# A change to a kernel

A Trainium2 kernel in Tile for eight cores. Each change is traced through the code before it is run; then its result is given, and at the end why.

## The inputs

From the reference program:

~~~python
kernel_name = 'mk_xattn_seq_d2_seqx_r4_65101f'
~~~

The reference program's inputs, by name, type and shape, before any split over the cores:

~~~text
x: bfloat16 [32, 128, 1024]
ctx_4096: bfloat16 [32, 128, 1024]
mask_Bx1x4096_ff1: bfloat16 [32, 1, 1024]
L0_xattn_W_in: bfloat16 [384, 128]
L0_xattn_b_in: bfloat16 [384]
L0_xattn_W_out: bfloat16 [128, 128]
L0_xattn_b_out: bfloat16 [128]
L1_xattn_W1: bfloat16 [6, 6]
L1_xattn_g1: bfloat16 [6]
L1_xattn_b1: bfloat16 [6]
L1_xattn_W2: bfloat16 [3, 6]
L1_xattn_g2: bfloat16 [3]
L1_xattn_b2: bfloat16 [3]
L1_xattn_W3: bfloat16 [1, 3]
L1_xattn_g3: bfloat16 [1]
L1_xattn_b3: bfloat16 [1]
~~~

## The kernel

This version passes the check below.

~~~python
import numpy as np
from concourse import mybir
from concourse.kernels.custom_comms.operand import get_peer_info
from concourse.libnrt import ArmIdentity
DT = mybir.dt
F32, BF16, F16, U16, I32 = DT.float32, DT.bfloat16, DT.float16, DT.uint16, DT.int32
ALU = mybir.AluOpType
ACT = mybir.ActivationFunctionType
AX = mybir.AxisListType
NCORE = 8
NB = 4
C = 128
T = 1024
NT = 8
K = 30
NSEG = 32
EPS = 1e-5
TINY = 1e-20
NEG = -1e9
GROUPS = [list(range(NCORE))]
def input_shard_spec():
    ax = ("core_a", "core_b", "hbm")
    return {
        "x": (ax, None, None),
        "ctx_4096": (ax, None, None),
        "mask_Bx1x4096_ff1": (ax, None, None),
    }
def kernel(tc, ins, outs):
    nc = tc.nc
    V, S, G, PE, SY = nc.vector, nc.scalar, nc.gpsimd, nc.tensor, nc.sync
    x_d, ctx_d, mask_d = ins["x"], ins["ctx_4096"], ins["mask_Bx1x4096_ff1"]
    out_d = outs[0]
    ident_np = np.eye(128, dtype=np.float32)
    p = np.arange(128)
    u = np.arange(144)
    sel_np = np.zeros((128, 3, 144), np.float32)
    for c in range(3):
        sel_np[:, c, :] = (u[None, :] == (16 * (p // 16) + 16)[:, None]) & (p % 16 == c)[:, None]
    nege_np = np.zeros((128, 3, K), np.float32)
    for c in range(3):
        nege_np[c, c, :] = -1.0
    const_np = np.concatenate([ident_np, sel_np.reshape(128, -1), nege_np.reshape(128, -1)], axis=1)
    ident_dram = nc.inline_tensor(ident_np, name="c_ident")
    const_dram = nc.inline_tensor(const_np, name="c_const")
    with (
        tc.sbuf_pool(name="const", bufs=1) as cp,
        tc.sbuf_pool(name="keep", bufs=1) as kp,
    ):
        ip_cm = tc.sbuf_pool(name="inp", bufs=1)
        ip = ip_cm.__enter__()
        top = kp.tile([128, NB * NT, 32], F32, name="top")
        h1s = kp.tile([128, 6, NB * 240], F32, name="h1s")
        xTs = kp.tile([128, NB, 32, 128], BF16, name="xTs")
        cnt = kp.tile([128, NB * NT], F32, name="cnt")
        stf = kp.tile([128, 3, NB, 6], F32, name="stf")
        crs = kp.tile([128, 3, NB], F32, name="crs")
        xn = kp.tile([128, NB, T], BF16, name="xn")
        attp = kp.tile([128, NB * 256], BF16, name="attp")
        def order(one, after):
            if one is not None:
                tc.add_manual_dep(one.ins, after.ins.name,
                                  mybir.DependencyInfo(mybir.DependencyClass.NoSync,
                                                       mybir.DependencyReason.SCHED_ONLY), reason="issue order")
        mhalf = ip.tile([128, 128], BF16, name="mhalf")
        V.memset(mhalf[:], -0.5)
        ctxb = ip.tile([128, NB, T], BF16, name="ctxb")
        for h in range(2):
            (SY, S)[h].dma_start(out=ctxb[:, 0, h * 512:(h + 1) * 512], in_=ctx_d[0, :, h * 512:(h + 1) * 512])
        table = ip.tile([128, NB, T], BF16, name="table")
        V.memset(table[:], 0.0)
        keys = []
        for i in range(3):
            kt = ip.tile([128, T], I32, name=f"key{i}")
            G.iota(kt[:], [[1, T]], base=0, channel_multiplier=0)
            keys.append(kt)
        constb = cp.tile([128, 128 + 3 * 144 + 3 * K], BF16, name="constb")
        G.dma_start(out=constb[:], in_=const_dram[:, :])
        ident = constb[:, 0:128]
        def sel(c, n):
            o = 128 + c * 144 + 16 - n
            return constb[:, o:o + 128]
        def nege(c):
            o = 128 + 3 * 144 + c * K
            return constb[0:3, o:o + K]
        winb = ip.tile([128, 3, 128], BF16, name="winb")
        SY.dma_start(out=winb[:], in_=ins["L0_xattn_W_in"][:, :].rearrange("(a o) c -> o a c", a=3))
        woutb = ip.tile([128, 128], BF16, name="woutb")
        SY.dma_start(out=woutb[:], in_=ins["L0_xattn_W_out"][:, :])
        brow = ip.tile([1, 512], BF16, name="brow")
        SY.dma_start(out=brow[0:1, 0:384], in_=ins["L0_xattn_b_in"][:].unsqueeze(0))
        SY.dma_start(out=brow[0:1, 384:512], in_=ins["L0_xattn_b_out"][:].unsqueeze(0))
        maskrow = ip.tile([1, NB * T], BF16, name="maskrow")
        SY.dma_start(out=maskrow[:], in_=mask_d[:, :, :].rearrange("b o t -> o (b t)"))
        SY.dma_start(out=ctxb[:, 1, :], in_=ctx_d[1, :, :])
        for g in range(8):
            SY.dma_start(
                out=table[16 * g:16 * g + 3, :, :],
                in_=ctx_d[:, 0:3, :].rearrange("b c t -> c b t"),
            )
        identf = ip.tile([128, 128], F32, name="identf")
        SY.dma_start(out=identf[:], in_=ident_dram[:, :])
        prm_row = ip.tile([1, 80], BF16, name="prm_row")
        offs = {}
        o = 0
        for nm in ("W1", "g1", "b1", "W2", "g2", "b2", "W3", "g3", "b3"):
            d = ins["L1_xattn_" + nm]
            fl = d[:, :].flatten() if len(d.shape) == 2 else d[:]
            n = fl.shape[0]
            SY.dma_start(out=prm_row[0:1, o:o + n], in_=fl.unsqueeze(0))
            offs[nm] = o
            o += n
        for b in range(2, NB):
            SY.dma_start(out=ctxb[:, b, :], in_=ctx_d[b, :, :])
        ones_f = cp.tile([128, 128], F32, name="ones_f")
        V.memset(ones_f[:], 1.0 / 128.0)
        ones_b = cp.tile([1, 128], BF16, name="ones_b")
        V.memset(ones_b[:], 1.0)
        mhalf_t = cp.tile([128, 1], F32, name="mhalf_t")
        V.memset(mhalf_t[:], -0.5)
        prm = cp.tile([128, 80], F32, name="prm")
        wT = ip.tile([128, 4, 128], BF16, name="wT")
        wpad = ip.tile([128, 2, 2, 128], BF16, name="wpad")
        bcol = ip.tile([128, 5], F32, name="bcol")
        bvb = ip.tile([128, 1], BF16, name="bvb")
        bhl = ip.tile([1, 2, 128], BF16, name="bhl")
        bpad = ip.tile([1, 4, 128], BF16, name="bpad")
        e17 = ip.tile([1, 128], BF16, name="e17")
        maskcol = ip.tile([128, NB * 8], F32, name="maskcol")
        w1p = ip.tile([128, 6, 3], F32, name="w1p")
        rs = ip.tile([128, 6], F32, name="rs")
        wid1 = [ip.tile([128, 6, 128], F32 if c == 0 else F16, name=f"wid1_{c}") for c in range(3)]
        wid2 = cp.tile([128, 21, 128], BF16, name="wid2")
        V.memset(wpad[:], 0.0)
        V.memset(bpad[:], 0.0)
        V.memset(e17[:], 0.0)
        V.memset(e17[0:1, :].rearrange("p (j d) -> p j d", j=4)[:, :, 17:18], 1.0)
        bp = bpad[:].rearrange("p a (j d) -> p a j d", j=4)
        V.tensor_scalar(bp[:, 0:2, :, 0:16], brow[0:1, 0:128].rearrange("p (a j d) -> p a j d", a=2, j=4),
                        0.25, None, op0=ALU.mult)
        V.memset(bp[:, 0:2, :, 17:18], 1.0)
        V.tensor_copy(bp[:, 2:4, :, 0:16], brow[0:1, 128:256].rearrange("p (a j d) -> p a j d", a=2, j=4))
        V.memset(bp[:, 2:4, :, 16:17], 1.0)
        w1q = ip.tile([128, 6, 6], F32, name="w1q")
        def setup(psp):
            wt = psp.tile([128, 4, 128], BF16, name="m")
            for a in range(3):
                PE.transpose(wt[:, a, :], winb[:, a, :], ident)
            PE.transpose(wt[:, 3, :], woutb[:], ident)
            V.tensor_copy(wT[:], wt[:])
            for a in range(2):
                V.tensor_scalar(
                    wpad[:, a, :, :].rearrange("p g (j d) -> p g j d", j=4)[:, :, :, 0:16],
                    wT[:, a, :].rearrange("p (g j d) -> p g j d", g=2, j=4),
                    0.25 if a == 0 else 1.0, None, op0=ALU.mult)
            bc = psp.tile([128, 512], F32, name="m")
            for a in range(4):
                PE.matmul(bc[:, a:a + 1], bpad[0:1, a, :], ones_b[0:1, 0:1], start=True, stop=True)
            PE.matmul(bc[:, 4:5], brow[0:1, 256:384], ones_b[0:1, 0:1], start=True, stop=True)
            for i in range(NB * 8):
                PE.matmul(bc[:, 8 + i:9 + i], maskrow[0:1, i * 128:(i + 1) * 128], ones_b[0:1, 0:1],
                          start=True, stop=True)
            V.tensor_copy(bcol[:], bc[:, 0:5])
            V.tensor_copy(bvb[:], bc[:, 4:5])
            V.tensor_copy(maskcol[:], bc[:, 8:8 + NB * 8])
            bo = psp.tile([1, 128], F32, name="m")
            PE.matmul(bo[:], bvb[:], wT[:, 3, :], start=True, stop=False)
            PE.matmul(bo[:], ones_b[0:1, 0:1], brow[0:1, 384:512], start=False, stop=True)
            V.tensor_copy(bhl[:, 0, :], bo[:])
            V.tensor_tensor(bhl[:, 1, :], bo[:], bhl[:, 0, :], op=ALU.subtract)
            pr = psp.tile([128, 80], F32, name="m")
            PE.matmul(pr[:, 0:o], ones_b[:], prm_row[:, 0:o], start=True, stop=True)
            V.tensor_copy(prm[:, 0:o], pr[:, 0:o])
            w1v = prm[:, offs["W1"]:offs["W1"] + 36].rearrange("p (j c) -> p j c", j=6)
            V.tensor_reduce(rs[:], w1v[:, :, 3:6], axis=AX.X, op=ALU.add)
            V.tensor_tensor(w1p[:], w1v[:, :, 0:3], w1v[:, :, 3:6], op=ALU.add)
            V.tensor_scalar(rs[:], rs[:], 1.0 / 3.0, None, op0=ALU.mult)
            V.tensor_tensor(w1p[:], w1p[:], rs[:].unsqueeze(2).to_broadcast([128, 6, 3]), op=ALU.subtract)
            V.tensor_scalar(w1p[:, :, 1:3], w1p[:, :, 1:3], 2.0, None, op0=ALU.mult)
            V.tensor_tensor(w1q[:, :, 0:3], w1p[:], w1p[:], op=ALU.mult)
            for i, (c, d) in enumerate(((0, 1), (0, 2), (1, 2))):
                V.scalar_tensor_tensor(w1q[:, :, 3 + i], w1p[:, :, c], 2.0, w1p[:, :, d], op0=ALU.mult, op1=ALU.mult)
        def diagonals():
            for c in range(3):
                for j in range(6):
                    yield G.tensor_scalar(wid1[c][:, j, :], identf[:], w1p[:, j, c:c + 1], None, op0=ALU.mult)
            for i, nm in [(i, "W2") for i in range(18)] + [(i, "W3") for i in range(3)]:
                yield G.tensor_scalar(wid2[:, (18 if nm == "W3" else 0) + i, :], ident,
                                      prm[:, offs[nm] + i:offs[nm] + i + 1], None, op0=ALU.mult)
        def exchange(nm, mine, n, pool):
            every = pool.tile([128, NCORE, n], F32, name="ev_" + nm)
            with tc.collective(replica_groups=GROUPS, shared_outs=[every[:]], sems=1) as cc:
                (recv,) = cc.sems
                inc = cc.remote_dma_broadcast_einops(every[:], mine, remote_sem=recv, repeat="R p f -> S p R f")
                cc.wait_inc(recv, inc, acquire=[every[:]])
            return every
        def total(nm, every, n, pool):
            tot = pool.tile([128, n], F32, name="tot_" + nm)
            V.tensor_reduce(tot[:], every[:].rearrange("p r f -> p f r"), axis=AX.X, op=ALU.add)
            return tot
        pows = {}
        def affine(nm, mean, e2, n, pool, goff, boff):
            var = pool.tile([128, n], F32, name="var_" + nm)
            V.tensor_tensor(var[:], mean, mean, op=ALU.mult)
            V.tensor_tensor(var[:], e2, var[:], op=ALU.subtract)
            V.tensor_scalar(var[:], var[:], 0.0, EPS, op0=ALU.max, op1=ALU.add)
            a = pool.tile([128, n], F32, name="a_" + nm)
            bb = pool.tile([128, n], F32, name="bb_" + nm)
            pows[nm] = G.tensor_tensor(a[:], var[:], mhalf_t[:].to_broadcast([128, n]), op=ALU.pow)
            V.tensor_tensor(a[:], a[:], prm[:, goff:goff + n], op=ALU.mult)
            V.tensor_tensor(bb[:], mean, a[:], op=ALU.mult)
            V.tensor_tensor(bb[:], prm[:, boff:boff + n], bb[:], op=ALU.subtract)
            return a, bb
        def bn_send(nm, mv, n, pool, psp):
            mine = pool.tile([128, 2, n], F32, name="mine_" + nm)
            V.tensor_copy(mine[:, 0, :], mv[:, :, 0])
            V.tensor_tensor(mine[:, 1, :], mv[:, :, 0], mv[:, :, 0], op=ALU.mult)
            V.tensor_tensor(mine[:, 1, :], mine[:, 1, :], mv[:, :, 1], op=ALU.add)
            ps = psp.tile([128, 2 * n], F32, name="bnp")
            PE.matmul(ps[:], ones_f[:], mine[:].rearrange("p a n -> p (a n)"), start=True, stop=True)
            snd = pool.tile([128, 2 * n], F32, name="snd_" + nm)
            V.tensor_scalar(snd[:], ps[:], 1.0 / NCORE, None, op0=ALU.mult)
            return exchange(nm, snd[:], 2 * n, pool)
        def bn_coef(nm, every, n, pool, goff, boff):
            tot = total(nm, every, 2 * n, pool)
            return affine(nm, tot[:, 0:n], tot[:, n:2 * n], n, pool, goff, boff)
        def bn_moments(mom, psp, tag):
            mvf = kp.tile([128, 3, 2], F32, name="mvf")
            for c in range(3):
                V.bn_aggr(mvf[:, c, :], stf[:, c])
            V.tensor_copy(mom[:, 0:3], mvf[:, :, 0])
            V.tensor_tensor(mom[:, 3:6], mvf[:, :, 0], mvf[:, :, 0], op=ALU.mult)
            V.tensor_tensor(mom[:, 3:6], mom[:, 3:6], mvf[:, :, 1], op=ALU.add)
            V.tensor_reduce(mom[:, 6:9], crs[:], axis=AX.X, op=ALU.add)
            V.tensor_scalar(mom[:, 6:9], mom[:, 6:9], 1.0 / (NB * 240), None, op0=ALU.mult)
            ps = psp.tile([128, 9], F32, name=tag)
            PE.matmul(ps[:], ones_f[:], mom[:], start=True, stop=True)
            snd = kp.tile([128, 9], F32, name="snd_1")
            V.tensor_scalar(snd[:], ps[:], 1.0 / NCORE, None, op0=ALU.mult)
            return exchange("b1", snd[:], 9, kp)
        def bn1_finish(every):
            tot = total("b1", every, 9, kp)
            pm = kp.tile([128, 6, 3], F32, name="pm1")
            pe = kp.tile([128, 6, 6], F32, name="pe1")
            mean = kp.tile([128, 6], F32, name="mean1")
            e2 = kp.tile([128, 6], F32, name="e21")
            V.tensor_tensor(pm[:], w1p[:], tot[:, 0:3].unsqueeze(1).to_broadcast([128, 6, 3]), op=ALU.mult)
            V.tensor_tensor(pe[:], w1q[:], tot[:, 3:9].unsqueeze(1).to_broadcast([128, 6, 6]), op=ALU.mult)
            V.tensor_reduce(mean[:], pm[:], axis=AX.X, op=ALU.add)
            V.tensor_reduce(e2[:], pe[:], axis=AX.X, op=ALU.add)
            return affine("b1", mean[:], e2[:], 6, kp, offs["g1"], offs["b1"])
        def flip(b, xs, bank):
            for h4 in range(2):
                ps = bank()
                for hh in range(4):
                    for q in range(4):
                        l = q * 8 + h4 * 4 + hh
                        PE.matmul(ps[32 * q:32 * q + 32, hh, :], xn[:, b, l::32], ident,
                                  start=True, stop=True, tile_position=(0, 32 * q))
                S.activation(xs[:, h4 * 4:h4 * 4 + 4, :], ps[:], ACT.Copy)
            for q in range(4):
                for j in range(4):
                    SY.dma_start(out=xTs[32 * j:32 * j + 32, b, q * 8:q * 8 + 8, :],
                                 in_=xs[32 * q:32 * q + 32, :, :])
        with (
            tc.sbuf_pool(name="w1", bufs=1) as wp1,
            tc.sbuf_pool(name="w2", bufs=2) as wp,
            tc.sbuf_pool(name="w3", bufs=3) as wp3,
            tc.psum_pool(name="psc", bufs=4) as psc,
            tc.psum_pool(name="psm", bufs=2) as psm,
            tc.psum_pool(name="psa", bufs=2) as psa,
        ):
            sqs, xbs, gts = {}, {}, {}
            def preload(which, after):
                one = S.preload_act_table_set(which)
                order(one, after)
            wsel = wp1.tile([96, 128], BF16, name="wsel")
            V.memset(wsel[:], 0.0)
            for i in range(3):
                V.memset(wsel[32 * i:32 * i + 1, :], 1.0)
            nm = wp1.tile([128, 4, 2, 128], BF16, name="nm")
            V.memset(nm[:], 0.0)
            vas = [wp1.tile([128, 4, 8, 17], BF16, name=f"va{i}") for i in range(2)]
            for va in vas:
                V.memset(va[:, :, :, 16:17], 1.0)
            def prep(b):
                xb = wp.tile([128, T], BF16, name="xb")
                SY.dma_start(out=xb[:], in_=x_d[b, :, :])
                xbs[b] = xb
                norms(b)
            def norms(b):
                sq = wp1.tile([128, T], F32, name="sq")
                hi = wp.tile([128, T], BF16, name="sqhi")
                lo = wp.tile([128, T], BF16, name="sqlo")
                S.activation(hi[:], ctxb[:, b, :], ACT.Square)
                S.activation(sq[:], ctxb[:, b, :], ACT.Square)
                (V if b == 0 else G).tensor_tensor(lo[:], sq[:], hi[:], op=ALU.subtract)
                if b == 0:
                    sqs[b] = [(mhalf[:], hi), (mhalf[:], lo)]
                    return
                parts = wp.tile([96, T], BF16, name="parts")
                nsq = wp1.tile([128, T], F32, name="sq")
                for h in range(2):
                    sl = slice(h * 512, (h + 1) * 512)
                    ps = psm.tile([128, 512], F32, name="m")
                    PE.matmul(ps[:], mhalf[:], hi[:, sl], start=True, stop=False)
                    PE.matmul(ps[:], mhalf[:], lo[:, sl], start=False, stop=True)
                    S.activation(parts[:, sl], ps[0:96, :], ACT.Copy)
                    S.activation(nsq[0:96, sl], ps[0:96, :], ACT.Copy)
                for i in (1, 2):
                    r = slice(0, 96 - 32 * i)
                    G.tensor_tensor(nsq[r, :], nsq[r, :], parts[r, :], op=ALU.subtract)
                    S.activation(parts[r, :], nsq[r, :], ACT.Copy)
                sqs[b] = [(wsel[:], parts)]
            def score(Ti):
                b, t = divmod(Ti, NT)
                lhs = ctxb[:, b, t * 128:(t + 1) * 128]
                pss = []
                for h in range(2):
                    ps = psc.tile([128, 512], F32, name="sc")
                    sl = slice(h * 512, (h + 1) * 512)
                    for i, (w, rows) in enumerate(sqs[b]):
                        PE.matmul(ps[:], w, rows[:, sl], start=(i == 0), stop=False)
                    PE.matmul(ps[:], lhs, ctxb[:, b, sl], start=False, stop=True)
                    pss.append(ps)
                return pss
            def make_keys(Ti, pss):
                kh = keys[Ti % 3][:].bitcast(F16)[:, 1::2]
                nb_ = wp3.tile([128, 1], F32, name="nb_")
                m8 = wp3.tile([128, 8], F32, name="m8")
                V.max(m8[:], pss[0][:, 0::4])
                V.tensor_scalar(nb_[:], m8[:, 3:4], -1.0, 2.0 ** -13, op0=ALU.mult, op1=ALU.add)
                for h in range(2):
                    S.activation(kh[:, h * 512:(h + 1) * 512], pss[h][:], ACT.Identity, bias=nb_[:])
            tail_of = {}
            def bulk(Ti, side=None):
                kf = keys[Ti % 3][:].bitcast(F32)
                cand = wp3.tile([128, 264], F32, name="cand")
                cv = cand[:, 8:264].rearrange("p (r s) -> p r s", r=8)
                for j in range(NSEG):
                    tail_of[Ti] = V.max(cv[:, :, j], kf[:, j::NSEG])
                    if side is not None and j % 4 == 1:
                        next(side, None)
                return cand
            def merge(Ti, cand):
                V.max(cand[:, 0:8], cand[:, 8 + 96:264])
                yield
                cur = cand[:, 0:104]
                for r in range(4):
                    tp = top[:, Ti, 8 * r:8 * r + 8]
                    V.max(tp, cur)
                    if r < 3:
                        yield
                        V.match_replace(cur, tp, cur, -3.0e38)
                        yield
            def check(Ti):
                junk = wp1.tile([128, T], BF16, name="junk")
                S.activation(junk[:], keys[Ti % 3][:].bitcast(F32), ACT.Sign, bias=top[:, Ti, K - 1:K], scale=-1.0,
                             accum_out=cnt[:, Ti:Ti + 1])
            def full_select(Ti):
                kc = wp1.tile([128, T], F32, name="sq")
                V.tensor_copy(kc[:], keys[Ti % 3][:].bitcast(F32))
                for r in range(4):
                    tp = top[:, Ti, 8 * r:8 * r + 8]
                    V.max(tp, kc[:])
                    if r < 3:
                        V.match_replace(kc[:], tp, kc[:], -3.0e38)
            def redo(b):
                norms(b)
                for t in range(NT):
                    make_keys(b * NT + t, score(b * NT + t))
                    full_select(b * NT + t)
                    if t % 2:
                        gather(b, t // 2)
                for _ in features(b, f3t):
                    pass
                if b < NB - 1:
                    layer1(b, f3)
            def gather(b, c4):
                if c4 == 0:
                    gts[b] = wp1.tile([128, 4, 960], BF16, name="gt")
                idx = wp.tile([128, 2, K], U16, name="idx")
                T0 = b * NT + 2 * c4
                G.tensor_copy(idx[:], top[:, T0:T0 + 2, :].bitcast(U16)[:, :, 0:2 * K:2])
                G.indirect_copy(
                    gts[b][:, c4, :],
                    table[:, b, :],
                    idx[:].rearrange("p a k -> p (a k)"),
                    i_know_this_is_slow=True)
            def relative(b, c, plane, p0, p1):
                gv = gts[b][:].rearrange("p c (i n) -> p c i n", n=16)
                for n in range(16):
                    PE.matmul(plane[:, p0 * 60:p1 * 60], sel(c, n), gv[:, p0:p1, :, n], start=(n == 0), stop=False)
                for t in range(2 * p0, 2 * p1):
                    PE.matmul(plane[:, t * K:(t + 1) * K], ctxb[0:3, b, t * 128:(t + 1) * 128], nege(c),
                              start=False, stop=(t == 2 * p1 - 1))
            def features(b, out=None):
                last = b == NB - 1 or out is not None
                f1 = lambda nm, k=1, dt=F32: wp1.tile([128, k, 240], dt, name=nm)
                xyz = f1("xyz", 3)
                sqr = f1("sqr", 3)
                def take(c, plane):
                    S.activation(sqr[:, c, :], plane, ACT.Square)
                    return S.activation(xyz[:, c, :], plane, ACT.Copy)
                if last:
                    pa = psc.tile([128, 512], F32, name="sc")
                    pb_ = psc.tile([128, 512], F32, name="sc")
                    planes = [pa[:, 0:240], pa[:, 240:480], pb_[:, 0:240]]
                    for c in range(3):
                        relative(b, c, planes[c], 0, 3)
                    yield
                    for c in range(3):
                        relative(b, c, planes[c], 3, 4)
                    for c in range(3):
                        one = S.activation(sqr[:, c, :], planes[c], ACT.Square)
                    preload("sqrt_and_others", one)
                    for c in range(3):
                        S.activation(xyz[:, c, :], planes[c], ACT.Copy)
                else:
                    for c in range(3):
                        pl = psm.tile([128, 240], F32, name="m")
                        relative(b, c, pl[:], 0, 4)
                        taken = take(c, pl[:])
                        yield
                s2 = f1("s2", 2)
                X = V if last else G
                X.tensor_tensor(s2[:, 1, :], sqr[:, 0, :], sqr[:, 1, :], op=ALU.add)
                X.tensor_tensor(s2[:, 0, :], s2[:, 1, :], sqr[:, 2, :], op=ALU.add)
                sc = f1("scl", 2)
                X.tensor_scalar(sc[:], s2[:], TINY, None, op0=ALU.max)
                rt = f1("rt", 2) if out is None else out[0]
                if last:
                    S.activation(rt[:], sc[:], ACT.Sqrt)
                else:
                    preload("natural_log_exp_and_others", taken)
                    S.activation(sc[:], sc[:], ACT.Ln)
                    S.activation(rt[:], sc[:], ACT.Exp, scale=0.5)
                    yield
                yz = f1("yz", 2)
                xp = f1("xp")
                V.scalar_tensor_tensor(yz[:, 0, :], s2[:, 0, :], TINY, xyz[:, 2, :], op0=ALU.is_ge, op1=ALU.mult)
                V.scalar_tensor_tensor(yz[:, 1, :], s2[:, 1, :], TINY, xyz[:, 1, :], op0=ALU.is_ge, op1=ALU.mult)
                V.scalar_tensor_tensor(xp[:, 0, :], s2[:, 1, :], TINY, xyz[:, 0, :], op0=ALU.is_ge, op1=ALU.mult)
                ax = f1("ax")
                S.activation(ax[:], xp[:], ACT.Abs)
                den = f1("sqr", 3)
                X.tensor_tensor(den[:, 0, :], rt[:, 0, :], rt[:, 1, :], op=ALU.add)
                X.tensor_tensor(den[:, 1, :], rt[:, 1, :], ax[:, 0, :], op=ALU.add)
                rd = f1("scl", 2)
                if last:
                    V.reciprocal(rd[:], den[:, 0:2, :])
                else:
                    S.activation(rd[:], den[:, 0:2, :], ACT.Ln)
                    S.activation(rd[:], rd[:], ACT.Exp, scale=-1.0)
                aa = f1("aa", 2, F16) if out is None else out[1]
                (V if last else G).tensor_tensor(rd[:], yz[:], rd[:], op=ALU.mult)
                S.activation(aa[:], rd[:], ACT.Arctan)
                ge = f1("ge", 1, DT.int32)
                V.tensor_scalar(ge[:], xp[:], 0.0, None, op0=ALU.is_ge)
                hs = f1("hs")
                V.tensor_scalar(hs[:, 0, :], yz[:, 1, :], 0.0, 0.5, op0=ALU.is_ge, op1=ALU.subtract)
                if not last:
                    yield
                ph = f1("ph", 1, F16) if out is None else out[2]
                V.scalar_tensor_tensor(ph[:, 0, :], hs[:, 0, :], float(np.pi), aa[:, 1, :], op0=ALU.mult,
                                       op1=ALU.subtract)
                V.copy_predicated(ph[:, 0, :], ge[:, 0, :], aa[:, 1, :])
                fp = [rt[:, 0, :], aa[:, 0, :], ph[:, 0, :]]
                for c in range(3):
                    V.bn_stats(stf[:, c, b, :], fp[c])
                for i, (c, d) in enumerate(((0, 1), (0, 2), (1, 2))):
                    V.scalar_tensor_tensor(xyz[:, i, :], fp[c], 1.0, fp[d], op0=ALU.mult, op1=ALU.mult,
                                           accum_out=crs[:, i, b:b + 1])
                if last:
                    if out is None:
                        f3.extend(fp)
                        f3t.extend((rt, aa, ph))
                    return
                yield
                layer1(b, fp)
            def layer1(b, fp):
                for jj in range(3):
                    hp = psm.tile([128, 2, 240], F32, name="m")
                    for j2 in range(2):
                        for c in range(3):
                            PE.matmul(hp[:, j2, :], wid1[c][:, 2 * jj + j2, :], fp[c],
                                      start=(c == 0), stop=(c == 2))
                    S.activation(h1s[:, 2 * jj:2 * jj + 2, b * 240:(b + 1) * 240], hp[:], ACT.Copy)
            halves = {}
            def attention(b, hf):
                if hf == 0:
                    zs = wp1.tile([128, T], F32, name="zs")
                    zst = wp.tile([128, 2, 6], F32, name="zst")
                    nrow = wp1.tile([1, T], BF16, name="nrow")
                    G.tensor_scalar(nrow[:], maskrow[0:1, b * T:(b + 1) * T], 0.0, NEG, op0=ALU.is_le, op1=ALU.mult)
                    halves[b] = zs, zst, nrow
                zs, zst, nrow = halves[b]
                tok = slice(hf * 512, (hf + 1) * 512)
                gl = slice(b * T + hf * 512, b * T + hf * 512 + 512)
                cx = ctxb[:, b, tok]
                qT = wp1.tile([128, 2, 512], BF16, name="qT")
                kT = wp1.tile([128, 2, 512], BF16, name="kT")
                q2T = wp1.tile([128, 2, 512], BF16, name="q2T")
                for g in range(2):
                    ps = psm.tile([128, 512], F32, name="m")
                    PE.matmul(ps[:], wpad[:, 0, g, :], cx, start=True, stop=True)
                    S.activation(qT[:, g, :], ps[:], ACT.Identity, bias=bcol[:, g:g + 1])
                    ps = psm.tile([128, 512], F32, name="m")
                    PE.matmul(ps[:], wpad[:, 1, g, :], cx, start=True, stop=False)
                    PE.matmul(ps[:], e17[:], nrow[0:1, tok], start=False, stop=True)
                    S.activation(kT[:, g, :], ps[:], ACT.Identity, bias=bcol[:, 2 + g:3 + g])
                va = vas[hf]
                ps = psm.tile([128, 4, 128], F32, name="m")
                for pr_ in range(4):
                    PE.matmul(ps[:, pr_, :], ctxb[:, b, hf * 512 + pr_ * 128:hf * 512 + (pr_ + 1) * 128],
                              wT[:, 2, :], start=True, stop=True)
                S.activation(va[:, :, :, 0:16], ps[:].rearrange("p a (h d) -> p a h d", h=8), ACT.Copy)
                def tiles(lhs, rhs, j):
                    dst = psa.tile([128, 4, 2, 64], F32, name="att")
                    r = slice(32 * j, 32 * j + 32)
                    for pr_ in range(4):
                        for g in range(2):
                            for c2 in range(2):
                                cs = slice(pr_ * 128 + c2 * 64, pr_ * 128 + c2 * 64 + 64)
                                PE.matmul(dst[64 * c2:64 * c2 + 64, pr_, g, :], lhs[r, g, cs], rhs[r, g, cs],
                                          start=True, stop=True, tile_position=(32 * j, 64 * c2))
                    return dst
                yield
                for j in range(4):
                    sj = tiles(qT, kT, j)
                    V.tensor_reduce(nm[:, :, :, 32 * j + 16], sj[:], axis=AX.X, op=ALU.max, negate=True)
                for g in range(2):
                    ps = psm.tile([128, 512], F32, name="m")
                    PE.matmul(ps[:], wpad[:, 0, g, :], cx, start=True, stop=False)
                    for pr_ in range(4):
                        PE.matmul(ps[:, pr_ * 128:(pr_ + 1) * 128], nm[:, pr_, g, :], ident,
                                  start=False, stop=(pr_ == 3))
                    S.activation(q2T[:, g, :], ps[:], ACT.Identity, bias=bcol[:, g:g + 1])
                yield
                pT = wp1.tile([128, 4, 4, 2, 64], BF16, name="pT")
                for j in range(4):
                    tj = tiles(kT, q2T, j)
                    S.activation(pT[:, j], tj[:], ACT.Exp)
                on = wp.tile([128, 4, 8, 16], BF16, name="on")
                obs = []
                for p2 in range(2):
                    ob = psa.tile([128, 512], F32, name="att")[:, 0:272].rearrange("p (a h d) -> p a h d", a=2, h=8)
                    for pi in range(2):
                        pr_ = 2 * p2 + pi
                        for h in range(8):
                            for c2 in range(2):
                                r = slice(64 * c2, 64 * c2 + 64)
                                PE.matmul(ob[r, pi, h, :], pT[r, h % 4, pr_, h // 4, :], va[r, pr_, h, :],
                                          start=True, stop=True, tile_position=(64 * c2, 64 * c2))
                    obs.append(ob)
                yield
                yield
                for p2 in range(2):
                    ob = obs[p2]
                    rc = wp.tile([128, 2, 8, 1], F32, name="rc")
                    V.tensor_scalar(rc[:], ob[:, :, :, 16:17], 1e-30, None, op0=ALU.max)
                    V.reciprocal(rc[:], rc[:])
                    mc = maskcol[:, b * 8 + hf * 4 + 2 * p2:b * 8 + hf * 4 + 2 * p2 + 2]
                    V.tensor_tensor(rc[:, :, :, 0], rc[:, :, :, 0], mc.unsqueeze(2).to_broadcast([128, 2, 8]),
                                    op=ALU.mult)
                    V.tensor_tensor(on[:, 2 * p2:2 * p2 + 2], ob[:, :, :, 0:16],
                                    rc[:].to_broadcast([128, 2, 8, 16]), op=ALU.mult)
                op_ = psm.tile([128, 512], BF16, name="m")
                for pr_ in range(4):
                    PE.transpose(op_[:, pr_ * 128:(pr_ + 1) * 128], on[:, pr_].rearrange("p h d -> p (h d)"),
                                 ident)
                oT = wp.tile([128, 512], BF16, name="oT")
                S.activation(oT[:], op_[:], ACT.Copy)
                zp = psm.tile([128, 512], F32, name="m")
                PE.matmul(zp[:], wT[:, 3, :], oT[:], start=True, stop=False)
                PE.matmul(zp[:], bhl[0:1, 0, :], maskrow[0:1, gl], start=False, stop=False)
                PE.matmul(zp[:], bhl[0:1, 1, :], maskrow[0:1, gl], start=False, stop=False)
                PE.matmul(zp[:], ident, xbs[b][:, tok], start=False, stop=True)
                S.activation(zs[:, tok], zp[:], ACT.Copy)
                yield
                V.bn_stats(zst[:, hf, :], zs[:, tok])
                if hf == 0:
                    return
                mv = wp.tile([128, 2], F32, name="mv")
                V.bn_aggr(mv[:], zst[:])
                ve = wp.tile([128, 1], F32, name="ve")
                rstd = wp.tile([128, 1], F32, name="rstd")
                nmr = wp.tile([128, 1], F32, name="nmr")
                G.tensor_scalar(ve[:], mv[:, 1:2], EPS, None, op0=ALU.add)
                G.tensor_tensor(rstd[:], ve[:], mhalf_t[:], op=ALU.pow)
                G.tensor_tensor(nmr[:], mv[:, 0:1], rstd[:], op=ALU.mult)
                G.tensor_scalar(nmr[:], nmr[:], -1.0, None, op0=ALU.mult)
                S.activation(xn[:, b, :], zs[:], ACT.Identity, bias=nmr[:], scale=rstd[:])
                if b == NB - 1:
                    return
                yield
                flip(b, wp.tile([128, 8, 128], BF16, name="xs"), lambda: psm.tile([128, 4, 128], F32, name="m"))
            prep(0)
            make_keys(0, score(0))
            make_keys(1, score(1))
            ready = {2: score(2)}
            setup(psm)
            att = []
            feat = []
            diags = diagonals()
            f3, f3t = [], []
            cands = {}
            def advance(gens):
                for gen in list(gens):
                    if next(gen, "end") == "end":
                        gens.remove(gen)
            for Ti in range(NB * NT):
                b, t = divmod(Ti, NT)
                if t % 4 == 0:
                    att.append(attention(b, t // 4))
                if Ti + 3 < NB * NT:
                    ready[Ti + 3] = score(Ti + 3)
                cands[Ti] = bulk(Ti, merge(Ti - 1, cands.pop(Ti - 1)) if Ti else None)
                if Ti:
                    check(Ti - 1)
                if Ti + 2 in ready:
                    make_keys(Ti + 2, ready.pop(Ti + 2))
                if Ti and t % 2 == 0:
                    gather((Ti - 1) // NT, (Ti - 1) % NT // 2)
                if Ti and t == 0:
                    feat.append(features(b - 1))
                for _ in range(3 if Ti < 7 else 1):
                    order(next(diags, None), tail_of[Ti])
                if t == 2 and b + 1 < NB:
                    prep(b + 1)
                if Ti == NB * NT - 1:
                    for _ in merge(Ti, cands.pop(Ti)):
                        pass
                    gather(NB - 1, 3)
                    check(Ti)
                    fl = features(NB - 1)
                    next(fl)
                    break
                advance(att)
                advance(feat)
            for _ in fl:
                pass
            flag = kp.tile([128, NB], F32, name="flag")
            flagi = kp.tile([1, NB + 1], I32, name="flagi")
            V.tensor_scalar(cnt[:], cnt[:], 965.0, None, op0=ALU.not_equal)
            V.tensor_reduce(flag[:], cnt[:].rearrange("p (b t) -> p b t", b=NB), axis=AX.X, op=ALU.max)
            fps = psm.tile([128, 2 * NB], F32, name="m")
            PE.matmul(fps[:, 0:NB], ones_f[:], flag[:], start=True, stop=True)
            V.tensor_scalar(flagi[:, 0:NB], fps[0:1, 0:NB], 0.0, None, op0=ALU.is_gt)
            V.tensor_reduce(flagi[:, NB:NB + 1], flagi[:, 0:NB], axis=AX.X, op=ALU.max)
            bound = dict(min_val=0, max_val=1, skip_runtime_bounds_check_because="a comparison's result")
            with tc.If(nc.values_load(flagi[0:1, NB:NB + 1], **bound)):
                for b in range(NB - 1):
                    with tc.If(nc.values_load(flagi[0:1, b:b + 1], **bound)):
                        redo(b)
                redo(NB - 1)
            mom = kp.tile([128, 9], F32, name="mom")
            send1 = bn_moments(mom, psm, "m")
            for gen in att:
                for _ in gen:
                    pass
            layer1(NB - 1, f3)
            a1, c1 = bn1_finish(send1)
            tc.no_sync_barrier()
        ip_cm.__exit__(None, None, None)
        COLS = NB * 240
        NCOL = NB * 256
        NQ, QC = 4, 64
        with (
            tc.sbuf_pool(name="p2", bufs=1) as q1,
        ):
            hb = h1s[:].rearrange("p j c -> p (j c)").bitcast(BF16)
            home = {a.logical: a.pa for a in (ArmIdentity(k, n=128) for k in range(128))}
            chip = {a: [home[a + r] for r in range(NCORE)] for a in home if a % NCORE == 0}
            ki = top[:].rearrange("p t k -> p (t k)").bitcast(I32)
            codes = {}
            code3 = (q1.tile([128, 256], I32, name="ci"), q1.tile([128, 256], BF16, name="cbf"),
                     q1.tile([128, 256], BF16, name="cpp"))
            rcvs = [q1.tile([128, NCORE * T], BF16, name=f"rcv{i}") for i in range(2)]
            bds = [q1.tile([128, 128, QC], BF16, name=f"bd{i}") for i in range(3)]
            for bd in bds[:2]:
                G.memset(bd[:], 0.0)
            nbd = [0]
            spreads = []
            def onehot_hi(b, pool):
                cb = slice(b * 256, (b + 1) * 256)
                ci, cbf, cpp = code3
                ohhi = pool.tile([128, 32, 256], BF16, name="ohhi")
                V.tensor_scalar(ci[:], ki[:, cb], 5, 31, op0=ALU.logical_shift_right, op1=ALU.bitwise_and)
                V.tensor_copy(cbf[:], ci[:])
                V.transpose(cpp[:], cbf[:])
                for j in range(32):
                    V.tensor_scalar(ohhi[:, j, :], cpp[:], float(j), None, op0=ALU.is_equal)
                return ohhi
            def onehot_lo(b):
                cb = slice(b * 256, (b + 1) * 256)
                ci, cbf, cpp = code3
                ohlo = q1.tile([128, NQ, 32, QC], BF16, name="ohlo")
                V.tensor_scalar(ci[:], ki[:, cb], 31, None, op0=ALU.bitwise_and)
                V.tensor_copy(cbf[:], ci[:])
                V.transpose(cpp[:], cbf[:])
                for j in range(32):
                    V.tensor_scalar(ohlo[:, :, j, :], cpp[:].rearrange("p (a c) -> p a c", a=NQ), float(j), None,
                                    op0=ALU.is_equal)
                return ohlo
            def scale(b, ohhi):
                for qt in range(NQ):
                    cq = slice(qt * QC, (qt + 1) * QC)
                    V.tensor_tensor(ohhi[:, :, cq], ohhi[:, :, cq],
                                    attp[:, b * 256 + qt * QC:b * 256 + (qt + 1) * QC].unsqueeze(1).to_broadcast(
                                        [128, 32, QC]), op=ALU.mult)
            def spread(ohlo, qt, two=True):
                bd = bds[nbd[0] % 3]
                nbd[0] += 1
                for q in range(4):
                    r = slice(32 * q, 32 * q + 32)
                    spreads.append((G if two and q % 2 else SY).dma_start(out=bd[r, r, :], in_=ohlo[r, qt, :, :]))
                return bd
            with tc.sbuf_pool(name="mlp", bufs=1) as mp, tc.sbuf_pool(name="mlp2", bufs=2) as mp2, \
                    tc.psum_pool(name="psb", bufs=1) as pb:
                g1 = [attp[:, 0:COLS]] + [hb[:, j * 2 * COLS:j * 2 * COLS + COLS] for j in range(5)]
                g2 = [hb[:, (2 * i + 1) * COLS:(2 * i + 2) * COLS] for i in range(3)]
                for j in range(6):
                    S.activation(g1[j], h1s[:, j, :], ACT.Identity, bias=c1[:, j:j + 1], scale=a1[:, j:j + 1])
                    V.scalar_tensor_tensor(g1[j], g1[j], 0.2, g1[j], op0=ALU.mult, op1=ALU.max)
                st2 = mp.tile([128, 3, 2, 6], F32, name="st2")
                h2 = [[pb.tile([128, 480], F32, name=f"h2_{i}_{s}") for s in range(2)] for i in range(3)]
                for j in range(6):
                    for i in range(3):
                        for s in range(2):
                            PE.matmul(h2[i][s][:], wid2[:, i * 6 + j, :], g1[j][:, s * 480:(s + 1) * 480],
                                      start=(j == 0), stop=(j == 5))
                            if j == 5:
                                V.bn_stats(st2[:, i, s, :], h2[i][s][:])
                mv2 = mp.tile([128, 3, 2], F32, name="mv2")
                for i in range(3):
                    V.bn_aggr(mv2[:, i, :], st2[:, i])
                every2 = bn_send("b2", mv2, 3, mp, pb)
                codes[0] = onehot_hi(0, q1)
                attbs = [mp.tile([128, NT, 32], BF16, name=f"attb{i}") for i in range(2)]
                for attb in attbs:
                    V.memset(attb[:], 0.0)
                flip(NB - 1, mp.tile([128, 8, 128], BF16, name="xs"),
                     lambda: pb.tile([128, 4, 128], F32, name="xps"))
                tc.no_sync_barrier()
                S.preload_act_table_set("exp_and_others")
                a2, c2_ = bn_coef("b2", every2, 3, mp, offs["g2"], offs["b2"])
                for i in range(3):
                    for s in range(2):
                        gs = g2[i][:, s * 480:(s + 1) * 480]
                        S.activation(gs, h2[i][s][:], ACT.Identity, bias=c2_[:, i:i + 1], scale=a2[:, i:i + 1])
                        V.scalar_tensor_tensor(gs, gs, 0.2, gs, op0=ALU.mult, op1=ALU.max)
                st3 = mp.tile([128, 1, 2, 6], F32, name="st3")
                h3 = h2[0]
                for i in range(3):
                    for s in range(2):
                        PE.matmul(h3[s][:], wid2[:, 18 + i, :], g2[i][:, s * 480:(s + 1) * 480],
                                  start=(i == 0), stop=(i == 2))
                for s in range(2):
                    V.bn_stats(st3[:, 0, s, :], h3[s][:])
                mv3 = mp.tile([128, 1, 2], F32, name="mv3")
                V.bn_aggr(mv3[:, 0, :], st3[:, 0])
                for h in range(4):
                    order(G.memset(bds[2][:, 32 * h:32 * h + 32, :], 0.0), pows["b2"])
                every3 = bn_send("b3", mv3, 1, mp, pb)
                ohlo = onehot_lo(0)
                bd0 = [spread(ohlo, qt, False) for qt in range(3)]
                a3, c3_ = bn_coef("b3", every3, 1, mp, offs["g3"], offs["b3"])
                lgs = [mp.tile([128, NT, K], F32, name=f"lg{b}") for b in range(NB)]
                for b in range(NB):
                    S.activation(lgs[b][:], h3[b // 2][:, (b % 2) * 240:(b % 2) * 240 + 240].rearrange(
                        "p (t k) -> p t k", k=K), ACT.Identity, bias=c3_[:], scale=a3[:])
                for b in range(NB):
                    lg = lgs[b]
                    V.scalar_tensor_tensor(lg[:], lg[:], 0.2, lg[:], op0=ALU.mult, op1=ALU.max)
                    mx = mp2.tile([128, NT], F32, name="mx")
                    V.tensor_reduce(mx[:], lg[:], axis=AX.X, op=ALU.max)
                    V.tensor_tensor(lg[:], lg[:], mx[:].unsqueeze(2).to_broadcast([128, NT, K]), op=ALU.subtract)
                    S.activation(lg[:], lg[:], ACT.Exp)
                    sm = mp2.tile([128, NT], F32, name="sm")
                    V.tensor_reduce(sm[:], lg[:], axis=AX.X, op=ALU.add)
                    V.reciprocal(sm[:], sm[:])
                    attb = attbs[b % 2]
                    V.tensor_tensor(attb[:, :, 0:K], lg[:], sm[:].unsqueeze(2).to_broadcast([128, NT, K]),
                                    op=ALU.mult)
                    V.transpose(attp[:, b * 256:(b + 1) * 256], attb[:].rearrange("p t k -> p (t k)"))
                    if b == 0:
                        scale(0, codes[0])
            at = hb[:, 0:8192].rearrange("p (l c q) -> p l c q", l=32, q=4)
            ots = [hb[:, 8192:8192 + T], hb[:, 8192 + T:8192 + 2 * T]]
            with (
                tc.sbuf_pool(name="fin", bufs=1) as fp_,
                tc.psum_pool(name="pat", bufs=4) as pat,
                tc.psum_pool(name="pag", bufs=1) as pag,
            ):
                def quarter(qt, ohhi, bd):
                    for i in range(4):
                        ps = pat.tile([128, 4, 4, 32], F32, name="atp")
                        for cc_ in range(16):
                            c, j = i * 16 + cc_, cc_ % 4
                            PE.matmul(ps[32 * j:32 * j + 32, cc_ // 4, :, :].rearrange("p q l -> p (q l)"),
                                      ohhi[:, :, qt * QC + c], bd[:, :, c], start=True, stop=True,
                                      tile_position=(0, 32 * j))
                        c0 = qt * (QC // 4) + i * 4
                        S.activation(at[:, :, c0:c0 + 4, :].rearrange("p l c q -> p c q l"), ps[:], ACT.Copy)
                def agg(b, t0, nt, ot):
                    cs = slice(t0 * 8, (t0 + nt) * 8)
                    xq = xn[:, b, :].rearrange("p (t q g j) -> p j t g q", t=NT, q=4, g=8)
                    ag = [pag.tile([128, 256], F32, name=f"ag{j}") for j in range(4)]
                    for l in range(32):
                        for j in range(4):
                            r = slice(32 * j, 32 * j + 32)
                            PE.matmul(ag[j][:, 0:nt * 32], xTs[r, b, l, :],
                                      at[r, l, cs, :].rearrange("p c q -> p (c q)"), start=(l == 0),
                                      stop=False, tile_position=(32 * j, 0))
                    oq = ot.rearrange("p (t q g j) -> p j t g q", t=nt, q=4, g=8)
                    for j in range(4):
                        for t in range(t0, t0 + nt):
                            PE.matmul(ag[j][:, (t - t0) * 32:(t - t0 + 1) * 32], ident, xq[:, j, t], start=False,
                                      stop=(t == t0 + nt - 1))
                        S.activation(oq[:, j], ag[j][:, 0:nt * 32].rearrange("p (t g q) -> p t g q", t=nt, g=8),
                                     ACT.Copy)
                def send(cc, recv, rcv, ot):
                    for arm in tc.SwitchCoreId([mybir.EngineType.Pool], n=128):
                        r = arm.logical % NCORE
                        to = home[arm.logical - r]
                        cc.remote_dma(rcv[:, r, :], ot, remote_sem=recv, pid=to.pnc, routing_id=to.rid,
                                      dma_engine_mask=get_peer_info(arm.pa, to).peer_dma_mask)
                        if r == 0:
                            inc = sum(bin(get_peer_info(src, arm.pa).peer_dma_mask).count("1")
                                      for src in chip[arm.logical])
                            cc.wait_inc(recv, inc, acquire=[rcv])
                def store(b, t0, nt, rcv, after=()):
                    st = SY.dma_start(
                        out=out_d[:, :, :].rearrange("(r b) c t -> b c r t", b=NB)[b, :, :, t0 * 128:(t0 + nt) * 128],
                        in_=rcv)
                    for one in after:
                        tc.add_manual_dep(st.ins, one.ins.name,
                                          mybir.DependencyInfo(mybir.DependencyClass.NoSync,
                                                               mybir.DependencyReason.SCHED_ONLY),
                                          reason="the spread goes first")
                H = NCORE * T // 2
                full = [rcv[:].rearrange("p (r f) -> p r f", r=NCORE) for rcv in rcvs]
                half = [rcvs[1][:, h * H:(h + 1) * H].rearrange("p (r f) -> p r f", r=NCORE) for h in range(2)]
                state = {"ohhi": codes[0], "bd": bd0, "pend": None}
                def begin(n):
                    cm = tc.collective(replica_groups=GROUPS, shared_outs=[rcv[:] for rcv in rcvs], sems=n,
                                       alternate_barrier_sems=True)
                    state["cm"], state["cc"] = cm, cm.__enter__()
                def body(b):
                    ohhi, bd = state["ohhi"], state["bd"]
                    last = b == NB - 1
                    quarter(0, ohhi, bd[0])
                    bd.append(spread(state["ohlo"] if b else ohlo, 3))
                    if state["pend"] is not None:
                        store(*state["pend"], after=spreads[-2:])
                    if b == 0:
                        for rcv in rcvs:
                            for h in range(4):
                                order(G.memset(rcv[:, h * 2048:(h + 1) * 2048], 0.0), pows["b3"])
                    if b % 2 == 0:
                        begin(2 + b // 2)
                    cc = state["cc"]
                    sems = cc.sems[b % 2:]
                    quarter(1, ohhi, bd[1])
                    if last:
                        agg(b, 0, 4, ots[1][:, 0:T // 2])
                        send(cc, sems[0], half[0], ots[1][:, 0:T // 2])
                        store(b, 0, 4, half[0])
                    quarter(2, ohhi, bd[2])
                    quarter(3, ohhi, bd[3])
                    if last:
                        agg(b, 4, 4, ots[1][:, T // 2:T])
                        send(cc, sems[1], half[1], ots[1][:, T // 2:T])
                        store(b, 4, 4, half[1])
                        return
                    state["ohhi"] = onehot_hi(b + 1, q1 if b % 2 else fp_)
                    state["ohlo"] = onehot_lo(b + 1)
                    scale(b + 1, state["ohhi"])
                    state["bd"] = [spread(state["ohlo"], qt) for qt in range(3)]
                    agg(b, 0, NT, ots[b % 2])
                    send(cc, sems[0], full[b % 2], ots[b % 2])
                    state["pend"] = b, 0, NT, full[b % 2]
                for b in range(NB):
                    body(b)
                    if b % 2 == 1:
                        state["cm"].__exit__(None, None, None)
~~~

## The check

Each version is built for the chip and then run in the instruction-level simulator with its race detector on. The run must end, and the outputs must be finite and agree with the reference within bounds. A version can fail by a data race, a semaphore race, a deadlock, NaN or inf, wrong values, a read of memory that it has not written, or a refusal by the build. The simulator fills memory that was never written with NaN and refuses most reads of bytes that still belong to an earlier tile. Tile gives a tile its slot at its first write; tiles of one tag take their slots in the order in which the code first writes them, while other ready work may be reordered; a deadlock over slots is found when the kernel is built. The race detector takes semaphore waits and drains, with what follows from them, as order. Queue order serves between TensorE's matmuls and transposes, except in the row-tile case below; on another engine it does not order a compute instruction's write after an earlier compute instruction's read, whatever the distance. It also counts as data races, when nothing orders them, two engines on one PSUM bank and 32-partition quadrant, reads included; two matmuls from different row tiles of one tiling mode into one bank and quadrant; and two Pool instructions in which different Q7 cores both read or both write the same 16 partitions, the cores being counted from each operand's start partition. A wait on an engine's compute instruction covers its earlier compute instructions. Most reads of SBUF or PSUM bytes last written under another tensor's name are refused, padding included.

## Change 1, to the kernel above

~~~diff
--- before.py
+++ after.py
@@ -435,6 +435,7 @@
                     S.activation(sc[:], sc[:], ACT.Ln)
                     S.activation(rt[:], sc[:], ACT.Exp, scale=0.5)
                     yield
+                    yield
                 yz = f1("yz", 2)
                 xp = f1("xp")
                 V.scalar_tensor_tensor(yz[:, 0, :], s2[:, 0, :], TINY, xyz[:, 2, :], op0=ALU.is_ge, op1=ALU.mult)
@@ -524,9 +525,10 @@
                                 PE.matmul(dst[64 * c2:64 * c2 + 64, pr_, g, :], lhs[r, g, cs], rhs[r, g, cs],
                                           start=True, stop=True, tile_position=(32 * j, 64 * c2))
                     return dst
+                early = [tiles(qT, kT, j) for j in range(2)]
                 yield
                 for j in range(4):
-                    sj = tiles(qT, kT, j)
+                    sj = early[j] if j < 2 else tiles(qT, kT, j)
                     V.tensor_reduce(nm[:, :, :, 32 * j + 16], sj[:], axis=AX.X, op=ALU.max, negate=True)
                 for g in range(2):
                     ps = psm.tile([128, 512], F32, name="m")
@@ -551,7 +553,9 @@
                                 r = slice(64 * c2, 64 * c2 + 64)
                                 PE.matmul(ob[r, pi, h, :], pT[r, h % 4, pr_, h // 4, :], va[r, pr_, h, :],
                                           start=True, stop=True, tile_position=(64 * c2, 64 * c2))
-                    obs.append(ob)
+                    obe = wp1.tile([128, 2, 8, 17], F32, name=f"obe{p2}")
+                    S.activation(obe[:], ob, ACT.Copy)
+                    obs.append(obe)
                 yield
                 yield
                 for p2 in range(2):
@@ -593,7 +597,7 @@
                 if b == NB - 1:
                     return
                 yield
-                flip(b, wp.tile([128, 8, 128], BF16, name="xs"), lambda: psm.tile([128, 4, 128], F32, name="m"))
+                flip(b, wp1.tile([128, 8, 128], BF16, name="xs"), lambda: psm.tile([128, 4, 128], F32, name="m"))
             prep(0)
             make_keys(0, score(0))
             make_keys(1, score(1))
~~~

### Trace

1. Hunks, in order.
 - `features`: a second `yield` after the Ln/Exp block on the non-last path. It moves every later section by one advance.
 - `attention`: `early` writes two psa "att" banks (bufs=2) before the first `yield`; j=0,1 are read after it.
 - `obs` now holds `obe0`/`obe1`, wp1, F32 [128,2,8,17], filled by ScalarE from `ob`.
 - `xs` in `flip` moves from wp (2 slots) to wp1 (1 slot).

2. Early tiles. Does another "att" tile come between write and read? At Ti=0, attention(0,0) writes tiles j=0,1; at Ti=1 the reduces of j=0 and j=1 are coded before, respectively, tiles j=2 and j=3. At Ti=4, `att` holds the older generator first: its section 5 reads `obs`, now SBUF, then the new one writes its early tiles. The older `ob` banks were last read by `S.activation(obe[:], ob, ACT.Copy)` at Ti=2. Slots are free, with no cycle. qT and kT are already written by the Identity activations above `early`. Tile orders PE and Vector on each bank.

3. `obe`: is it overwritten early? It is written in section 3 (Ti=2) and read in section 5 (Ti=4); the next write is at Ti=6. The readers `ob[:, :, :, 16:17]` and `ob[:, :, :, 0:16]` index a tile of the same shape. All 2·8·17 columns of `ob` are written by matmuls over 17 columns of `va`, with both 64-partition halves covered. ScalarE reading PSUM into SBUF is legal. This closes.

4. `xs` with one slot: flip(b) runs once per b, eight steps apart, and its DMAs are the last readers. A later flip can only wait for them.

5. Space, in bytes per partition while the w pools are open.
 - kp: 4096+23040+32768+128+288+64+8192+2048, plus about 992 of small tiles = 71616.
 - cp: 1312+512+256+32+320+5376 = 7808.
 - ip: ctxb, table and maskrow 24576, keys 12288, wid1 6144, the rest 7296 = 50304.
 - wp1 before: 53408. The change adds 2·1088+2048, giving 57632.
 - wp: 2·10624 = 21248 after losing 2·2048. wp3: 3·1120 = 3360.
 - Sum 211968 against about 208 KiB (about 212,800). It fits by about 850; the growth is 128.

6. Does the extra `yield` keep all sections inside the loop? Sections of `features(b)` for b<3 are now:
 - 1, 2, 3: planes c=0,1,2
 - 4: s2 through Exp
 - 5: empty
 - 6: yz through hs
 - 7: ph, bn_stats, products, then `yield`
 - 8: `layer1(b, fp)`.

 First trip: features(0) is appended at Ti=8 and advanced in the same iteration, so section 8 falls at Ti=15. features(1) starts at Ti=16 and reaches section 8 at Ti=23. Both finish before their successor, so the bufs=1 tags (`rt`, `aa`, `ph`) are read before they are rewritten.

7. Last trip: features(2) is appended at Ti=24. Advances come at Ti=24,25,26,27,28,29,30, which is seven. At Ti=31 `if Ti == NB * NT - 1:` ends in `break`, ahead of `advance(feat)`. Section 8 is left over. Before the change, layer1 was section 7 and ran at Ti=30.

8. Is the remainder drained elsewhere? After the loop, `for _ in fl: pass` drains features(3) only, and `for gen in att:` drains attention only. Nothing iterates `feat`. The explicit call is `layer1(NB - 1, f3)`, which writes columns 720:960. `redo(b)` calls `layer1(b, f3)` for b<3, but only under `tc.If` on a failed count, normally not taken. So `h1s[:, 2 * jj:2 * jj + 2, b * 240:(b + 1) * 240]` with b=2, columns 480:720 of all six planes, has no executed writer.

9. Who reads it? `S.activation(g1[j], h1s[:, j, :], ACT.Identity, ...)` reads all 960 columns, 480:720 included. `h1s` is a kp tile opened near the start, with no earlier tenant in these lines, so those bytes were never written and hold the NaN fill. `stf` and `crs` for b=2 were written in section 7, so the b1 statistics stay sound, and nothing fails on them earlier. Beyond that read, NaN would enter h2, the bn2 statistics and every output.

10. Weighing. The attention hunks, `xs` and the space sum close. The dropped `layer1(2, fp)` is certain on every schedule, since it is fixed at trace time. The forecast is a read of never-written `h1s` bytes at the first g1 activation. The same fault could be labelled NaN, but the unwritten read is met first.

Verdict before the run: it reads memory that it has not written, or goes out of bounds (chance of passing: 3 in 100).

### Result

The version read memory that it had not written, or went out of bounds.

~~~text
concourse.bass_interp.WorkerFailure: Worker process crashed during simulation: 1 (exit code 1), 2 (exit code 1), 3 (exit code 1), 4 (exit code 1), 5 (exit code 1), 6 (exit code 1)
Worker 1 raised RuntimeError: Attempt to read data for sbuf tensor h1s_104 (id: 7) accessed memory that's partially uninitialized
(The other workers' errors are in this exception's `raised`, and on stderr.)
~~~

## Trying a fix

Steps 7 and 8 of the trace found it: the partially uninitialized `h1s_104` is the `h1s` whose columns 480:720 the stranded `layer1(2, fp)` should write. The repair must run `feat`'s remainder before `fl` rewrites the single-slot `rt`, `aa` and `ph`.

~~~diff
--- before.py
+++ after.py
@@ -642,4 +642,7 @@
                 advance(att)
                 advance(feat)
+            for gen in feat:
+                for _ in gen:
+                    pass
             for _ in fl:
                 pass
~~~

At the end `feat` holds only features(2), suspended before its layer1. Draining it writes columns 480:720 from rt, aa and ph before features(3) rewrites those tags, and before any redo. It allocates three more turns of the psm tag m, each released by its copy, and no SBUF, so the space that already built is unchanged. The remaining risk is a fault in the attention hunks or the single xs slot that the crash hid. Chance of passing: 90 in 100.

The patched version passed the check.

The run confirms that emitting the stranded `layer1(2, fp)` cures the fault; on a chip the patched version was not run. No line of the change is undone, but this call is now coded after the loop. "must run `feat`'s remainder before" is not shown: in the passing kernel `gather(1, 0)` is already coded before features(0)'s last read of the single-slot `gt`. The attention hunks and `xs` were run only together, never one by one.

## Why change 1 failed

A Python generator emits only the instructions it is advanced to; the rule comes from the code. Before the change, six yields put `layer1` on the seventh and last call, with none to spare. A chip would be harmed too: the program lacks those instructions, so whatever bytes stand in the columns would feed the second batch norm and the outputs (not run).

The trace in hindsight. Steps 7 and 8 decided it, and they hold. The space sum recounts to the same total, and the failing run already showed that the build accepted space and slots. The patched version keeps the early tiles, `obe` and the single `xs` slot, and they pass in the simulator. The g1 activation of step 9 remains the likely reader, since the message names a buffer and no instruction.

To carry over. When a `yield` is added to a generator stepped by a loop, count the advances left to the last instance before the loop breaks, and look for a drain of that list afterwards.
